# Start-up load order, a separate bias semaphore, and one shared tail order for the ScalarE and VectorE work of the first two slots

A Trainium2 kernel in raw Bass, reviewed for correctness before it was run.

## The reference

~~~python
import numpy as np
import jax
import jax.numpy as jnp
def _softmax(x, axis=-1):
    return jax.nn.softmax(x, axis=axis)
def _gelu(x):
    return jax.nn.gelu(x, approximate=True)
def _silu(x):
    return jax.nn.silu(x)
def _sigmoid(x):
    return jax.nn.sigmoid(x)
def _layernorm(x, axis=-1, eps=1e-5):
    m = jnp.mean(x, axis=axis, keepdims=True)
    v = jnp.var(x, axis=axis, keepdims=True)
    return (x - m) / jnp.sqrt(v + eps)
def _scatter_add(tgt, idx, src, axis=0):
    return tgt.at[idx].add(src)
def _segment_sum(src, seg, n):
    return jax.ops.segment_sum(src, seg, n)
kernel_name = 'mk_adj_preln_d1_adj_1024_567e30'
def setup_inputs(seed: int = 0):
    np.random.seed(seed)
    _w = jnp.asarray
    def _rec_inputs():
        import jax
        import jax.numpy as jnp
        _gk = jax.random.key(seed)
        x = -0.0003929 + 0.9999 * jax.random.normal(jax.random.fold_in(_gk, 1), (32, 512, 1024), jnp.float32)
        _a = jax.random.bernoulli(jax.random.fold_in(_gk, 2), 0.0625, (512, 512))
        _a = jnp.logical_or(_a, jnp.swapaxes(_a, -1, -2))
        _a = jnp.logical_or(_a, jnp.eye(512, dtype=bool))
        _af = _a.astype(jnp.float32)
        _af = _af * jax.random.uniform(jax.random.fold_in(_gk, 3), (512, 512), jnp.float32, 0.05, 0.198159)
        adj = _af
        return x, adj
    x, adj = _rec_inputs()
    def _L0_gnn_setup():
        import jax, jax.numpy as jnp
        import numpy as np
        NEG_SLOPE = 0.01
        key = jax.random.key(seed)
        k1, k2, k3, k4, k5 = jax.random.split(key, 5)
        B, C, N, O = (32, 512, 1024, 512)
        x = jax.random.normal(k1, (B, C, N), dtype=jnp.float32)
        wq = jax.random.normal(k2, (C,), dtype=jnp.float32) * (1.0 / np.sqrt(C))
        wk = jax.random.normal(k3, (C,), dtype=jnp.float32) * (1.0 / np.sqrt(C))
        wm = jax.random.normal(k4, (O, C), dtype=jnp.float32) * (1.0 / np.sqrt(C))
        bm = jax.random.normal(k5, (O,), dtype=jnp.float32) * 0.01
        return {'x': x, 'wq': wq, 'wk': wk, 'wm': wm, 'bm': bm}
    _L0_gnn_all = _L0_gnn_setup()
    _L0_gnn_in = {k: v for k, v in _L0_gnn_all.items() if k in ('wq', 'wk', 'bm', )}
    del _L0_gnn_all
    return {
        "x": x,
        "adj": adj,
        "L0_gnn_wq": _L0_gnn_in["wq"],
        "L0_gnn_wk": _L0_gnn_in["wk"],
        "L0_gnn_bm": _L0_gnn_in["bm"],
    }
def reference(x, adj, L0_gnn_wq, L0_gnn_wk, L0_gnn_bm):
    import jax
    import jax.numpy as jnp
    def _L0_gnn_ref(x, wq, wk, wm, bm):
        import jax, jax.numpy as jnp
        import numpy as np
        NEG_SLOPE = 0.01
        q = jnp.einsum('c,bcn->bn', wq, x)
        k = jnp.einsum('c,bcn->bn', wk, x)
        scores = q[:, None, :] + k[:, :, None]
        scores = jnp.where(scores > 0, scores, NEG_SLOPE * scores)
        att = jax.nn.softmax(scores, axis=-1)
        agg = jnp.einsum('bcn,bmn->bcm', x, att)
        out = jnp.einsum('oc,bcm->bom', wm, agg) + bm[None, :, None]
        return jax.nn.relu(out)
    h = jnp.maximum(_layernorm(x, axis=-1), 0.0)
    x = x + _L0_gnn_ref(h, L0_gnn_wq, L0_gnn_wk, adj, L0_gnn_bm)
    return x
_drawn_inputs = setup_inputs
def setup_inputs(seed=0):
    import zlib
    import numpy as np
    out = dict(_drawn_inputs(seed))
    spreads = {}
    factors = {'L0_gnn_wq': 8.0, 'L0_gnn_wk': 8.0, 'L0_gnn_bm': 8.0}
    for name, (base, spread) in spreads.items():
        noise = np.random.default_rng([zlib.crc32(name.encode()), seed]).standard_normal(out[name].shape)
        drawn = base * np.exp(spread * noise) if base else spread * noise
        out[name] = jnp.asarray(drawn.astype(out[name].dtype))
    for name, factor in factors.items():
        out[name] = (out[name] * factor).astype(out[name].dtype)
    return out
~~~

## The kernel before

This version passed the check below.

~~~python
import concourse.bass as bass
from concourse import mybir
from contextlib import ExitStack
def preln_graph_attention_kernel(
    nc: bass.Bass,
    x: bass.AP,
    adj: bass.AP,
    wq: bass.AP,
    wk: bass.AP,
    bm: bass.AP,
    out: bass.AP,
):
    f32, f16, bf16, u32 = mybir.dt.float32, mybir.dt.float16, mybir.dt.bfloat16, mybir.dt.uint32
    ALU = mybir.AluOpType
    ACT = mybir.ActivationFunctionType
    AX = mybir.AxisListType
    NB, C, N = x.shape
    O = adj.shape[0]
    P = 128
    CT, OT, NT = C // P, O // P, N // P
    MH = 512
    HALVES = N // MH
    GROUPS = HALVES * OT
    XS = 3
    OB = 4
    WC = O + 2
    WB = WC // 2
    EPS = 1e-5
    SLOPE = 0.01
    ATT_SCALE = 2.0 ** 15
    Z_CAP = 80.0
    MIN_SCALE = 2.0 ** -120
    EXPONENT_BITS = 0x7F800000
    q_dram = nc.dram_tensor("q_row", [N], f32).ap()
    ab_dram = nc.dram_tensor("ab_rows", [2, N], f32).ap()
    ctx = ExitStack()
    with ctx:
        def sb(name, shape, dt):
            return ctx.enter_context(nc.sbuf_tensor(name, shape, dt))
        def sem(name):
            return ctx.enter_context(nc.semaphore(name))
        x_sb = sb("x_sb", [P, XS, CT, N], f32)
        h_sb = sb("h_sb", [P, 2, CT, N], f16)
        y_sb = sb("y_sb", [P, 2, 2, NT, WC], f16)
        att_sb = sb("att_sb", [P, 2, 2, NT, N], f16)
        w_sb = sb("w_sb", [P, 2, CT, WC], f16)
        rows = sb("rows", [P, 2, N], f32)
        xn = sb("xn", [P, 2, N], f32)
        att_a = sb("att_a", [P, 2, N], f32)
        att_f = sb("att_f", [P, 2, N], f32)
        unused = sb("unused", [P, 2, N], bf16)
        stats = sb("stats", [P, CT, 2, 6], f32)
        mean_var = sb("mean_var", [P, CT, 2], f32)
        var_eps = sb("var_eps", [P, CT], f32)
        minus_half = sb("minus_half", [P, CT], f32)
        minus_one = sb("minus_one", [P, CT], f32)
        three_halves = sb("three_halves", [P, CT], f32)
        eps = sb("eps", [P, CT], f32)
        rs0 = sb("rs0", [P, CT], f32)
        rs1 = sb("rs1", [P, CT], f32)
        rs2 = sb("rs2", [P, CT], f32)
        rs3 = sb("rs3", [P, CT], f32)
        rstd = sb("rstd", [P, CT], f32)
        shift = sb("shift", [P, CT], f32)
        qk_col = sb("qk_col", [P, 2, 2, NT], f32)
        qmax = sb("qmax", [P, 3], f32)
        z_col = sb("z_col", [P, 2, NT], f32)
        r_col = sb("r_col", [P, NT], f32)
        e_col = sb("e_col", [P, 2, NT], f32)
        den = sb("den", [P, NT], f32)
        rden = sb("rden", [P, NT], f32)
        ab_col = sb("ab_col", [P, 2, NT], f32)
        bias = sb("bias", [P, OT], f32)
        out_scale = sb("out_scale", [P, OT], f32)
        qk_scale = sb("qk_scale", [P, 2], f32)
        prep = att_sb[:, 0, :, :, :].rearrange("p a t m -> p (a t m)").bitcast(f32)
        adj_f = prep[:, 0:OT * C].rearrange("p (o c) -> p o c", o=OT)
        adj_s = prep[:, OT * C:2 * OT * C].rearrange("p (o c) -> p o c", o=OT)
        qk_all = prep[:, 2 * OT * C:2 * OT * C + 2 * C].rearrange("p (j c) -> p j c", j=2)
        at = 2 * OT * C + 2 * C
        ident = prep[:, at:at + P]
        qk_w = prep[:, at + P:at + P + 2 * CT].rearrange("p (j c) -> p j c", j=2)
        qk_ws = prep[:, at + P + 8:at + P + 8 + 2 * CT].rearrange("p (j c) -> p j c", j=2)
        amax = prep[:, at + P + 16:at + P + 22]
        amax_g = prep[:, at + P + 24:at + P + 30]
        pow2 = prep[:, at + P + 32:at + P + 38]
        inv2 = prep[:, at + P + 40:at + P + 46]
        h_one = att_sb[:, 1, :, 0:CT, :]
        psY = ctx.enter_context(nc.psum_tensor("psY", [P, 2, 2, 512], f32))
        psO = ctx.enter_context(nc.psum_tensor("psO", [P, OB, MH], f32))
        x_loaded = [[sem(f"x_loaded{o}_{p}") for p in range(2)] for o in range(CT)]
        x_stored = [sem(f"x_stored{o}") for o in range(OT)]
        s_adj = [sem(f"adj_loaded{o}") for o in range(OT)]
        s_w = sem("vectors_loaded")
        s_prep = sem("prep_step")
        s_ident = sem("ident_ready")
        s_const = sem("const_ready")
        s_wT = sem("adj_transposed")
        s_whi = sem("w_hi_ready")
        s_w_ready = sem("w_ready")
        s_stats = sem("stats_ready")
        s_mv = sem("mean_var_ready")
        s_rs = sem("rstd_step")
        s_rstd = sem("rstd_ready")
        s_xn = sem("xn_ready")
        s_hhi = sem("h_hi_ready")
        s_h = sem("h_ready")
        s_ydone = sem("y_done")
        s_yhi = sem("y_hi_ready")
        s_y = sem("y_ready")
        s_qk = sem("qk_ready")
        s_qout = sem("q_in_dram")
        s_qbc = sem("q_spread")
        s_qmax = sem("qmax_step")
        s_z = sem("z_step")
        s_e = sem("e_ready")
        s_den = sem("den_ready")
        s_rden = sem("rden_ready")
        s_ab = sem("ab_ready")
        s_about = sem("ab_in_dram")
        s_abbc = sem("ab_spread")
        s_qk0 = sem("qk_done")
        s_a = sem("att_a_ready")
        s_af = sem("att_f_ready")
        s_ahi = sem("att_hi_ready")
        s_att = sem("att_ready")
        s_odone = sem("out_done")
        s_relu = sem("relu_ready")
        s_added = sem("residual_added")
        block = ctx.enter_context(nc.Block())
        def slots(eng, slot):
            for s in (-1, 0, 1):
                slot(s, s % 2)
            with eng.Fori(0, (NB - 4) // 2) as i:
                for par in range(2):
                    slot(eng.snap(2 * i + (2 + par)), par)
            for s in (NB - 2, NB - 1):
                slot(s, s % 2)
        def ahead(s):
            return NB - 1 - s if isinstance(s, int) else 2
        def is_slot(s, *which):
            return isinstance(s, int) and s in which
        def tiles_before(b):
            return 0 if is_slot(b, 0, 1) else NT if is_slot(b, NB - 1) else NT // 2
        def steps_before_y(s, t):
            if tiles_before(s) > 0:
                return 1
            return 0 if t < (6 if is_slot(s, 0) else 2) else 3
        def x_tile(b, o, lo=0, hi=N):
            if isinstance(b, int):
                return x_sb[:, b % XS, o, lo:hi]
            return x_sb[:, bass.ds(b, 1), o, lo:hi]
        def x_slot(eng, b):
            return b if isinstance(b, int) else eng.snap(b % XS)
        def h_of(b):
            return h_one if is_slot(b, 1) else h_sb
        def flat(b, ap):
            return ap if isinstance(b, int) else ap.rearrange("p (a n) -> p a n", a=1)
        @block.sync
        def _(sp):
            for o in range(OT):
                sp.dma_start(adj_f[:, o, :], adj[o * P:(o + 1) * P, :]).then_inc(s_adj[o], 16)
            def load_x(b, par, stored):
                xs = x_slot(sp, b)
                for o in range(CT):
                    if not is_slot(b, *range(XS)):
                        sp.wait_ge(x_stored[o], stored)
                    src = x[b, o * P:(o + 1) * P, :] if isinstance(b, int) else \
                        x[bass.ds(b, 1), o * P:(o + 1) * P, :].rearrange("b p n -> p b n")
                    sp.dma_start(x_tile(xs, o), src).then_inc(x_loaded[o][par], 16)
            load_x(0, 0, 0)
            load_x(1, 1, 0)
            sp.wait_ge(s_mv, 1)
            load_x(2, 0, 0)
            def slot(s, par):
                xs = None if is_slot(s, -1) else x_slot(sp, s)
                if ahead(s) >= 2 and not is_slot(s, -1, 0):
                    load_x(s + 2, par, s * 16)
                if ahead(s) >= 1:
                    sp.wait_ge(s_qk, s + 2)
                    sp.dma_start(q_dram.rearrange("(p t) -> p t", t=NT), qk_col[:, 1 - par, 0, :]).then_inc(s_qout, 16)
                    if not is_slot(s, -1):
                        sp.wait_ge(s_att, (s + 1) * NT)
                        sp.nop(nofuse=True)
                    sp.wait_ge(s_qout, (s + 2) * 16)
                    sp.dma_start(rows[:, 0, :], q_dram.rearrange("(a n) -> a n", a=1).broadcast_to([P, N]))\
                      .then_inc(s_qbc, 16)
                    sp.wait_ge(s_ab, s + 2)
                    sp.dma_start(ab_dram.rearrange("j (p t) -> p j t", t=NT), ab_col[:, :, :]).then_inc(s_about, 16)
                    sp.wait_ge(s_about, (s + 2) * 16)
                    sp.dma_start(rows[:, :, :],
                                 ab_dram.rearrange("(a j) n -> a j n", a=1).broadcast_to([P, 2, N]))\
                      .then_inc(s_abbc, 16)
                if not is_slot(s, -1):
                    for o in range(OT):
                        sp.wait_ge(s_added, s * GROUPS + (CT + GROUPS - OT + o + 1))
                        dst = out[s, o * P:(o + 1) * P, :] if isinstance(s, int) else \
                            out[bass.ds(s, 1), o * P:(o + 1) * P, :].rearrange("b p n -> p b n")
                        sp.dma_start(dst, x_tile(xs, o)).then_inc(x_stored[o], 16)
            slots(sp, slot)
            for o in range(OT):
                sp.wait_ge(x_stored[o], 16 * NB)
        @block.gpsimd
        def _(pool):
            nc.gpsimd.memset(ident, 0.0).then_inc(s_ident, 1)
            nc.gpsimd.memset(minus_half[:, :], -0.5)
            nc.gpsimd.memset(minus_one[:, :], -1.0)
            nc.gpsimd.memset(three_halves[:, :], 1.5)
            nc.gpsimd.memset(eps[:, :], EPS).then_inc(s_const, 1)
            pool.wait_ge(s_ident, 1)
            nc.gpsimd.affine_select(out=ident, in_=ident, compare_op=ALU.not_equal, fill=1.0, base=0,
                                    pattern=[[-1, P]], channel_multiplier=1).then_inc(s_ident, 1)
            pool.wait_ge(s_const, 1)
            def inverse_root(b):
                STEPS = 8
                pool.wait_ge(s_mv, b + 1)
                nc.gpsimd.tensor_tensor(var_eps[:, :], mean_var[:, :, 1], eps[:, :], ALU.add).then_inc(s_rs, 1)
                pool.wait_ge(s_rs, b * STEPS + 1)
                nc.gpsimd.tensor_tensor(rs0[:, :], var_eps[:, :], minus_half[:, :], ALU.pow).then_inc(s_rs, 1)
                pool.wait_ge(s_rs, b * STEPS + 2)
                nc.gpsimd.tensor_tensor(rs1[:, :], var_eps[:, :], rs0[:, :], ALU.mult).then_inc(s_rs, 1)
                pool.wait_ge(s_rs, b * STEPS + 3)
                nc.gpsimd.tensor_tensor(rs2[:, :], rs1[:, :], rs0[:, :], ALU.mult).then_inc(s_rs, 1)
                pool.wait_ge(s_rs, b * STEPS + 4)
                nc.gpsimd.tensor_tensor(rs3[:, :], rs2[:, :], minus_half[:, :], ALU.mult).then_inc(s_rs, 1)
                pool.wait_ge(s_rs, b * STEPS + 5)
                nc.gpsimd.tensor_tensor(rs1[:, :], rs3[:, :], three_halves[:, :], ALU.add).then_inc(s_rs, 1)
                pool.wait_ge(s_rs, b * STEPS + 6)
                nc.gpsimd.tensor_tensor(rstd[:, :], rs1[:, :], rs0[:, :], ALU.mult).then_inc(s_rs, 1)
                pool.wait_ge(s_rs, b * STEPS + 7)
                nc.gpsimd.tensor_tensor(rs3[:, :], mean_var[:, :, 0], rstd[:, :], ALU.mult).then_inc(s_rs, 1)
                pool.wait_ge(s_rs, b * STEPS + 8)
                nc.gpsimd.tensor_tensor(shift[:, :], rs3[:, :], minus_one[:, :], ALU.mult).then_inc(s_rstd, 1)
            inverse_root(0)
            def slot(s, par):
                if ahead(s) >= 2:
                    inverse_root(s + 2)
            slots(pool, slot)
        @block.scalar
        def _(act):
            for j, w in enumerate((wq, wk)):
                act.dma_start(qk_all[:, j, :], w.rearrange("(a c) -> a c", a=1).broadcast_to([P, C])).then_inc(s_w, 16)
            for j, w in enumerate((wq, wk)):
                act.dma_start(qk_w[:, j, :], w.rearrange("(t p) -> p t", p=P), allow_slow_non_contiguous=True)\
                   .then_inc(s_w, 16)
            act.dma_start(bias[:, :], bm.rearrange("(t p) -> p t", p=P), allow_slow_non_contiguous=True)\
               .then_inc(s_w, 16)
            for c in range(CT):
                act.wait_ge(s_wT, CT)
                nc.scalar.activation(w_sb[:, 0, c, 0:O], psO[:, c, :], ACT.Copy).then_inc(s_whi, 1)
            def h_hi(b, o, xs):
                if o == 0:
                    act.wait_ge(s_rstd, b + 1)
                if not is_slot(b, 0, 1):
                    act.wait_ge(s_h, b * CT + (o - 1))
                    nc.scalar.activation(flat(b, xn[:, o % 2, :]), x_tile(xs, o), ACT.Identity,
                                         bias=shift[:, o:o + 1], scale=rstd[:, o:o + 1]).then_inc(s_xn, 1)
                nc.scalar.activation(flat(b, h_of(b)[:, 0, o, :]), x_tile(xs, o), ACT.Relu,
                                     bias=shift[:, o:o + 1], scale=rstd[:, o:o + 1]).then_inc(s_hhi, 1)
            def exps(b, par):
                q = qk_col[:, par, 0, :]
                act.wait_ge(s_z, b * 2 + 2)
                nc.scalar.activation(rows[:, 1, :], rows[:, 0, :], ACT.Exp, bias=qmax[:, 2:3], scale=SLOPE)
                nc.scalar.activation(r_col[:, :], z_col[:, 1, :], ACT.Exp)
                nc.scalar.activation(rows[:, 0, :], rows[:, 0, :], ACT.Exp, bias=qmax[:, 1:2]).then_inc(s_e, 1)
                nc.scalar.activation(e_col[:, 0, :], q, ACT.Exp, bias=qmax[:, 1:2])
                nc.scalar.activation(e_col[:, 1, :], q, ACT.Exp, bias=qmax[:, 2:3], scale=SLOPE).then_inc(s_e, 1)
            def att_a_part(b, par, t):
                if t == 0:
                    act.wait_ge(s_e, b * 2 + 2)
                    act.wait_ge(s_abbc, b * 16 + 16)
                if not (is_slot(b, 0) and t < 2):
                    act.wait_ge(s_af, b * NT + (t - 1))
                nc.scalar.activation(att_a[:, t % 2, :], rows[:, 0, :], ACT.Copy,
                                     scale=e_col[:, 0, t:t + 1]).then_inc(s_a, 1)
            def att_hi(b, par, t):
                act.wait_ge(s_af, b * NT + (t + 1))
                nc.scalar.activation(att_sb[:, par, 0, t, :], att_f[:, t % 2, :], ACT.Copy).then_inc(s_ahi, 1)
            def att_steps(b, par, lo, hi):
                for t in range(lo, hi, 2):
                    for step in (att_a_part, att_hi):
                        for u in (t, t + 1):
                            step(b, par, u)
                            yield
            def y_hi(b, par, t):
                act.wait_ge(s_ydone, b * NT + (t + 1))
                nc.scalar.activation(y_sb[:, par, 0, t, :].rearrange("p (j c) -> p j c", j=2),
                                     psY[:, t % 2, :, 0:WB], ACT.Copy).then_inc(s_yhi, 1)
            def relu(s, g):
                act.wait_ge(s_odone, s * GROUPS + (g + 1))
                nc.scalar.activation(psO[:, g % OB, :], psO[:, g % OB, :], ACT.Relu,
                                     bias=bias[:, g % OT:g % OT + 1],
                                     scale=out_scale[:, g % OT:g % OT + 1]).then_inc(s_relu, 1)
            for o in range(CT):
                h_hi(0, o, 0)
            def slot(s, par):
                if is_slot(s, -1):
                    for t in range(NT):
                        y_hi(0, 0, t)
                        if t == 3:
                            exps(0, 0)
                        if 3 <= t < 3 + CT:
                            h_hi(1, t - 3, 1)
                    return
                steps = att_steps(s, par, tiles_before(s), NT)
                for t in range(NT if ahead(s) >= 1 else 0):
                    for _ in range(steps_before_y(s, t)):
                        next(steps, None)
                    y_hi(s + 1, 1 - par, t)
                for _ in steps:
                    pass
                xs = x_slot(act, s + 2) if ahead(s) >= 2 else None
                if is_slot(s, 0, 1):
                    if s == 1:
                        exps(2, 0)
                    for g in range(4):
                        relu(s, g)
                    if s == 0:
                        exps(1, 1)
                    for o in range(CT):
                        h_hi(s + 2, o, xs)
                    relu(s, 4)
                else:
                    relu(s, 0)
                    if ahead(s) >= 1:
                        exps(s + 1, 1 - par)
                    relu(s, 1)
                    if ahead(s) >= 2:
                        h_hi(s + 2, 0, xs)
                        h_hi(s + 2, 1, xs)
                    relu(s, 2)
                    if ahead(s) >= 2:
                        h_hi(s + 2, 2, xs)
                        h_hi(s + 2, 3, xs)
                    relu(s, 3)
                    relu(s, 4)
                if ahead(s) >= 1:
                    steps = att_steps(s + 1, 1 - par, 0, tiles_before(s + 1))
                    for _ in range(4):
                        next(steps, None)
                    relu(s, 5)
                    for _ in steps:
                        pass
                else:
                    relu(s, 5)
                relu(s, 6)
                relu(s, 7)
            slots(act, slot)
        @block.vector
        def _(dve):
            def layer_stats(b, par, o, xs):
                dve.wait_ge(x_loaded[o][par], b * 8 + (16 - 8 * par))
                for j in range(2):
                    step = nc.vector.bn_stats(stats[:, o, j, :], x_tile(xs, o, j * 512, (j + 1) * 512))
                if o < CT - 1:
                    return
                step.then_inc(s_stats, 1)
                dve.wait_ge(s_stats, b + 1)
                dve.nop(nofuse=True)
                for o in range(CT):
                    step = nc.vector.bn_aggr(mean_var[:, o, :], stats[:, o, :, :].rearrange("p a b -> p (a b)"))
                step.then_inc(s_mv, 1)
            def layer_norm(b, o):
                if o == 0:
                    dve.wait_ge(s_rstd, b + 1)
                if not (b == 0 and o < 2):
                    dve.wait_ge(s_h, b * CT + (o - 1))
                nc.vector.tensor_scalar(xn[:, o % 2, :], x_tile(b, o), mean_var[:, o, 0:1], rstd[:, o:o + 1],
                                        ALU.subtract, ALU.mult).then_inc(s_xn, 1)
            def h_lo(b, o):
                dve.wait_ge(s_xn, b * CT + (o + 1))
                dve.wait_ge(s_hhi, b * CT + (o + 1))
                nc.vector.scalar_tensor_tensor(h_of(b)[:, 1, o, :], xn[:, o % 2, :], 0.0,
                                               h_of(b)[:, 0, o, :], ALU.max, ALU.subtract).then_inc(s_h, 1)
            for o in range(OT):
                dve.wait_ge(s_adj[o], 16)
                nc.vector.reduce_max(amax[:, o:o + 1], adj_f[:, o, :], AX.X, apply_absolute_value=True)
            dve.wait_ge(s_w, 16 * 5)
            for j in range(2):
                step = nc.vector.reduce_max(amax[:, OT + j:OT + j + 1], qk_all[:, j, :], AX.X,
                                            apply_absolute_value=True)
            step.then_inc(s_prep, 1)
            dve.wait_ge(s_prep, 1)
            nc.vector.tensor_scalar(amax_g, amax, MIN_SCALE, None, ALU.max).then_inc(s_prep, 1)
            dve.wait_ge(s_prep, 2)
            nc.vector.tensor_scalar(pow2.bitcast(u32), amax_g.bitcast(u32), EXPONENT_BITS, None,
                                    ALU.bitwise_and).then_inc(s_prep, 1)
            dve.wait_ge(s_prep, 3)
            nc.vector.reciprocal(inv2, pow2).then_inc(s_prep, 1)
            nc.vector.tensor_scalar(out_scale[:, :], pow2[:, 0:OT], 1.0 / ATT_SCALE, None, ALU.mult)
            nc.vector.tensor_copy(qk_scale[:, :], pow2[:, OT:OT + 2])
            dve.wait_ge(s_prep, 4)
            for o in range(OT):
                nc.vector.tensor_scalar(adj_s[:, o, :], adj_f[:, o, :], inv2[:, o:o + 1], None, ALU.mult)
            for j in range(2):
                step = nc.vector.tensor_scalar(qk_ws[:, j, :], qk_w[:, j, :], inv2[:, OT + j:OT + j + 1], None,
                                               ALU.mult)
            step.then_inc(s_prep, 1)
            dve.wait_ge(s_prep, 5)
            w_vec = [w_sb[:, i, :, O:WC].rearrange("p c j -> p j c") for i in range(2)]
            nc.vector.tensor_copy(w_vec[0], qk_ws).then_inc(s_prep, 1)
            layer_stats(0, 0, 0, 0)
            dve.wait_ge(s_prep, 6)
            nc.vector.tensor_tensor(w_vec[1], qk_ws, w_vec[0], ALU.subtract)
            for o in range(1, CT):
                layer_stats(0, 0, o, 0)
            for c in range(CT):
                dve.wait_ge(s_whi, c + 1)
                nc.vector.tensor_tensor(w_sb[:, 1, c, 0:O], psO[:, c, :], w_sb[:, 0, c, 0:O], ALU.subtract)\
                  .then_inc(s_added, 1)
            for o in (0, 2):
                for step in (layer_norm, h_lo):
                    step(0, o)
                    step(0, o + 1)
            def y_lo(b, par, t):
                dve.wait_ge(s_yhi, b * NT + (t + 1))
                if not is_slot(b, 0):
                    step = nc.vector.tensor_tensor(qk_col[:, par, :, t], psY[:, t % 2, 1, WB - 2:WB],
                                                   qk_scale[:, :], ALU.mult)
                    if t == NT - 1:
                        step.then_inc(s_qk, 1)
                nc.vector.tensor_tensor(y_sb[:, par, 1, t, :].rearrange("p (j c) -> p j c", j=2),
                                        psY[:, t % 2, :, 0:WB],
                                        y_sb[:, par, 0, t, :].rearrange("p (j c) -> p j c", j=2),
                                        ALU.subtract).then_inc(s_y, 1)
            def q_max(b, par):
                dve.wait_ge(s_qbc, b * 16 + 16)
                nc.vector.reduce_max(qmax[:, 0:1], rows[:, 0, :], AX.X).then_inc(s_qmax, 1)
                dve.wait_ge(s_qmax, b + 1)
                nc.vector.tensor_scalar(z_col[:, 0, :], qk_col[:, par, 1, :], qmax[:, 0:1], 1.0 - SLOPE,
                                        ALU.add, ALU.mult).then_inc(s_z, 1)
                nc.vector.tensor_scalar(qmax[:, 1:2], qmax[:, 0:1], -1.0, None, ALU.mult)
                nc.vector.tensor_scalar(qmax[:, 2:3], qmax[:, 0:1], -SLOPE, None, ALU.mult)
                dve.wait_ge(s_z, b * 2 + 1)
                nc.vector.tensor_scalar(z_col[:, 1, :], z_col[:, 0, :], Z_CAP, None, ALU.min).then_inc(s_z, 1)
            def denominator(b, t):
                if t == 0:
                    dve.wait_ge(s_e, b * 2 + 1)
                if not (is_slot(b, 0) and t < 2):
                    dve.wait_ge(s_den, b * NT + (t - 1))
                nc.vector.scalar_tensor_tensor(unused[:, t % 2, :], rows[:, 0, :], r_col[:, t:t + 1],
                                               rows[:, 1, :], ALU.mult, ALU.max,
                                               accum_out=den[:, t:t + 1]).then_inc(s_den, 1)
            def a_and_b(b):
                dve.wait_ge(s_den, b * NT + NT)
                nc.vector.reciprocal(rden[:, :], den[:, :]).then_inc(s_rden, 1)
                dve.wait_ge(s_rden, b + 1)
                nc.vector.tensor_scalar(ab_col[:, 1, :], rden[:, :], ATT_SCALE, None, ALU.mult)
                nc.vector.scalar_tensor_tensor(ab_col[:, 0, :], rden[:, :], ATT_SCALE, r_col[:, :],
                                               ALU.mult, ALU.mult).then_inc(s_ab, 1)
            def att_sum(b, par, t):
                if t == 0:
                    dve.wait_ge(s_e, b * 2 + 2)
                dve.wait_ge(s_a, b * NT + (t + 1))
                if not (is_slot(b, 0) and t < 2):
                    dve.wait_ge(s_att, b * NT + (t - 1))
                nc.vector.scalar_tensor_tensor(att_f[:, t % 2, :], rows[:, 1, :], e_col[:, 1, t:t + 1],
                                               att_a[:, t % 2, :], ALU.mult, ALU.max).then_inc(s_af, 1)
            def att_lo(b, par, t):
                dve.wait_ge(s_ahi, b * NT + (t + 1))
                nc.vector.tensor_tensor(att_sb[:, par, 1, t, :], att_f[:, t % 2, :],
                                        att_sb[:, par, 0, t, :], ALU.subtract).then_inc(s_att, 1)
            def att_steps(b, par, lo, hi):
                for t in range(lo, hi, 2):
                    for step in (att_sum, att_lo):
                        for u in (t, t + 1):
                            step(b, par, u)
                            yield
            def add(s, g, xs):
                half, o = divmod(g, OT)
                dve.wait_ge(s_relu, s * GROUPS + (g + 1))
                xt = x_tile(xs, o, half * MH, (half + 1) * MH)
                nc.vector.tensor_tensor(xt, flat(s, psO[:, g % OB, :]), xt, ALU.add).then_inc(s_added, 1)
            def slot(s, par):
                if is_slot(s, -1):
                    dve.wait_ge(s_qk0, 1)
                    for j in range(2):
                        step = nc.vector.tensor_scalar(qk_col[:, 0, j, :], psO[:, OB - 1, j:2 * NT:2],
                                                       qk_scale[:, j:j + 1], None, ALU.mult)
                    step.then_inc(s_qk, 1)
                    for t in range(NT):
                        y_lo(0, 0, t)
                        if t < 2:
                            layer_stats(1, 1, 2 * t, 1)
                            layer_stats(1, 1, 2 * t + 1, 1)
                        elif t == 2:
                            q_max(0, 0)
                        elif t < 7:
                            step = (h_lo, layer_norm)[t % 2]
                            for o in range(2):
                                step(1, (t - 3) // 2 * 2 + o)
                    return
                steps = att_steps(s, par, tiles_before(s), NT)
                for t in range(NT if ahead(s) >= 1 else 0):
                    if is_slot(s, 0):
                        if t < 4:
                            denominator(0, 2 * t)
                            denominator(0, 2 * t + 1)
                        elif t == 4:
                            a_and_b(0)
                        if t in (4, 5):
                            layer_stats(2, 0, 2 * (t - 4), 2)
                            layer_stats(2, 0, 2 * (t - 4) + 1, 2)
                    for _ in range(steps_before_y(s, t)):
                        next(steps, None)
                    y_lo(s + 1, 1 - par, t)
                for _ in steps:
                    pass
                xs = x_slot(dve, s)
                if ahead(s) >= 2 and not is_slot(s, 0):
                    xs2 = x_slot(dve, s + 2)
                    for o in range(CT):
                        layer_stats(s + 2, par, o, xs2)
                if is_slot(s, 0):
                    for g in range(4):
                        add(s, g, xs)
                    q_max(1, 1)
                    for t in range(NT):
                        denominator(1, t)
                        if 1 <= t <= CT:
                            h_lo(2, t - 1)
                    a_and_b(1)
                    add(s, 4, xs)
                    for g in range(5, GROUPS):
                        add(s, g, xs)
                    return
                if ahead(s) >= 1:
                    q_max(s + 1, 1 - par)
                if is_slot(s, 1):
                    for t in range(2):
                        denominator(2, t)
                    for g in range(4):
                        add(1, g, xs)
                    for t in range(2, NT):
                        denominator(2, t)
                    a_and_b(2)
                    h_lo(3, 0)
                    h_lo(3, 1)
                else:
                    add(s, 0, xs)
                    if ahead(s) >= 1:
                        for t in range(NT // 2):
                            denominator(s + 1, t)
                    add(s, 1, xs)
                    if ahead(s) >= 1:
                        for t in range(NT // 2, NT):
                            denominator(s + 1, t)
                        a_and_b(s + 1)
                    add(s, 2, xs)
                    if ahead(s) >= 2:
                        h_lo(s + 2, 0)
                        h_lo(s + 2, 1)
                    add(s, 3, xs)
                if ahead(s) >= 2:
                    h_lo(s + 2, 2)
                    h_lo(s + 2, 3)
                if ahead(s) >= 1:
                    steps = att_steps(s + 1, 1 - par, 0, tiles_before(s + 1))
                    for g in (4, 5):
                        for _ in range(4):
                            next(steps, None)
                        add(s, g, xs)
                    for _ in steps:
                        pass
                else:
                    add(s, 4, xs)
                    add(s, 5, xs)
                add(s, 6, xs)
                add(s, 7, xs)
            slots(dve, slot)
        @block.tensor
        def _(pe):
            pe.wait_ge(s_ident, 2)
            pe.wait_ge(s_prep, 5)
            for c in range(CT):
                for o in range(OT):
                    step = nc.tensor.transpose(psO[:, c, o * P:(o + 1) * P], adj_s[:, o, c * P:(c + 1) * P], ident)
                step.then_inc(s_wT, 1)
            pe.wait_ge(s_added, CT)
            def y_gemm(b, par):
                for t in range(NT):
                    if not (is_slot(b, 0) and t < 2):
                        pe.wait_ge(s_y, b * NT + (t - 1))
                    for c in range(CT):
                        if t == 0:
                            pe.wait_ge(s_h, b * CT + (c + 1))
                        for n, (hp, wp) in enumerate(((0, 0), (0, 1), (1, 0))):
                            for j in range(2):
                                step = nc.tensor.matmul(psY[:, t % 2, j, 0:WB], h_of(b)[:, hp, c, t:N:NT],
                                                        w_sb[:, wp, c, j * WB:(j + 1) * WB],
                                                        start=(c == 0 and n == 0), stop=(c == CT - 1 and n == 2))
                    step.then_inc(s_ydone, 1)
            def out_part(s, par, g, t):
                half, o = divmod(g, OT)
                if t == 0:
                    pe.wait_ge(s_added, s * GROUPS + (g + 1))
                if g == 0:
                    pe.wait_ge(s_y, s * NT + (t + 1))
                    pe.wait_ge(s_att, s * NT + (t + 1))
                for n, (yp, ap) in enumerate(((0, 0), (0, 1), (1, 0))):
                    step = nc.tensor.matmul(psO[:, g % OB, :], y_sb[:, par, yp, t, o * P:(o + 1) * P],
                                            att_sb[:, par, ap, t, half * MH:(half + 1) * MH],
                                            start=(t == 0 and n == 0), stop=(t == NT - 1 and n == 2))
                if t == NT - 1:
                    step.then_inc(s_odone, 1)
            def out_gemm(s, par):
                if tiles_before(s) == 0:
                    for t in range(NT):
                        for g in range(OT):
                            out_part(s, par, g, t)
                for g in range(OT if tiles_before(s) == 0 else 0, GROUPS):
                    for t in range(NT):
                        out_part(s, par, g, t)
            for c in range(CT):
                pe.wait_ge(s_h, c + 1)
            for t in range(NT):
                for c in range(CT):
                    for n, (hp, wp) in enumerate(((0, 0), (0, 1), (1, 0))):
                        step = nc.tensor.matmul(psO[:, OB - 1, 2 * t:2 * t + 2], h_sb[:, hp, c, t:N:NT],
                                                w_sb[:, wp, c, O:WC],
                                                start=(c == 0 and n == 0), stop=(c == CT - 1 and n == 2))
            step.then_inc(s_qk0, 1)
            def slot(s, par):
                if ahead(s) >= 1:
                    y_gemm(s + 1, 1 - par)
                if is_slot(s, 0):
                    pe.wait_ge(s_qk, 1)
                if not is_slot(s, -1):
                    out_gemm(s, par)
            slots(pe, slot)
_INS = ['x', 'adj', 'L0_gnn_wq', 'L0_gnn_wk', 'L0_gnn_bm']
def kernel(**inputs):
    import numpy as _np
    import concourse.bacc as _bacc
    from concourse import mybir as _mybir
    from concourse.bass_utils import run_bass_kernel_spmd as _run
    nc = _bacc.Bacc("TRN2", target_bir_lowering=False, num_devices=1)
    arrays, args = {}, []
    for name in _INS:
        a = _np.ascontiguousarray(inputs[name])
        arrays[f"in_{name}_dram"] = a
        args.append(nc.dram_tensor(f"in_{name}_dram", a.shape, _mybir.dt.from_np(a.dtype), kind="ExternalInput").ap())
    shape = _np.shape(inputs['x'])
    args.append(nc.dram_tensor("out_0_dram", shape, _mybir.dt.float32, kind="ExternalOutput").ap())
    preln_graph_attention_kernel(nc, *args)
    r = _run(nc, [arrays], core_ids=[0])
    return r.results[0]["out_0_dram"]
~~~

## The change

The change shortens start-up by interleaving the first x tile with the adjacency loads and running its layer-norm statistics between the adjacency maxima. The bias vector gets its own semaphore, so VectorE no longer waits for it. The special tails of slots 0 and 1 are folded into the steady-state order of relu, exponentials, normalisation, denominators and residual adds. Slot 1 keeps two differences: six denominators run ahead of its first add, and ScalarE runs `exps(2, 0)` before `relu(1, 0)`.

~~~diff
--- before.py
+++ after.py
@@ -91,8 +91,9 @@
         x_loaded = [[sem(f"x_loaded{o}_{p}") for p in range(2)] for o in range(CT)]
         x_stored = [sem(f"x_stored{o}") for o in range(OT)]
         s_adj = [sem(f"adj_loaded{o}") for o in range(OT)]
         s_w = sem("vectors_loaded")
+        s_bias = sem("bias_loaded")
         s_prep = sem("prep_step")
         s_ident = sem("ident_ready")
         s_const = sem("const_ready")
         s_wT = sem("adj_transposed")
@@ -157,19 +158,24 @@
         def flat(b, ap):
             return ap if isinstance(b, int) else ap.rearrange("p (a n) -> p a n", a=1)
         @block.sync
         def _(sp):
-            for o in range(OT):
+            def load_adj(o):
                 sp.dma_start(adj_f[:, o, :], adj[o * P:(o + 1) * P, :]).then_inc(s_adj[o], 16)
-            def load_x(b, par, stored):
+            def load_x(b, par, stored, tiles=range(CT)):
                 xs = x_slot(sp, b)
-                for o in range(CT):
+                for o in tiles:
                     if not is_slot(b, *range(XS)):
                         sp.wait_ge(x_stored[o], stored)
                     src = x[b, o * P:(o + 1) * P, :] if isinstance(b, int) else \
                         x[bass.ds(b, 1), o * P:(o + 1) * P, :].rearrange("b p n -> p b n")
                     sp.dma_start(x_tile(xs, o), src).then_inc(x_loaded[o][par], 16)
-            load_x(0, 0, 0)
+            load_adj(0)
+            load_adj(1)
+            load_x(0, 0, 0, [0])
+            load_adj(2)
+            load_adj(3)
+            load_x(0, 0, 0, range(1, CT))
             load_x(1, 1, 0)
             sp.wait_ge(s_mv, 1)
             load_x(2, 0, 0)
             def slot(s, par):
@@ -243,9 +249,10 @@
             for j, w in enumerate((wq, wk)):
                 act.dma_start(qk_w[:, j, :], w.rearrange("(t p) -> p t", p=P), allow_slow_non_contiguous=True)\
                    .then_inc(s_w, 16)
             act.dma_start(bias[:, :], bm.rearrange("(t p) -> p t", p=P), allow_slow_non_contiguous=True)\
-               .then_inc(s_w, 16)
+               .then_inc(s_bias, 16)
+            act.wait_ge(s_bias, 16)
             for c in range(CT):
                 act.wait_ge(s_wT, CT)
                 nc.scalar.activation(w_sb[:, 0, c, 0:O], psO[:, c, :], ACT.Copy).then_inc(s_whi, 1)
             def h_hi(b, o, xs):
@@ -309,32 +316,25 @@
                     y_hi(s + 1, 1 - par, t)
                 for _ in steps:
                     pass
                 xs = x_slot(act, s + 2) if ahead(s) >= 2 else None
-                if is_slot(s, 0, 1):
-                    if s == 1:
-                        exps(2, 0)
-                    for g in range(4):
-                        relu(s, g)
-                    if s == 0:
-                        exps(1, 1)
-                    for o in range(CT):
-                        h_hi(s + 2, o, xs)
-                    relu(s, 4)
+                if is_slot(s, 1):
+                    exps(2, 0)
+                    relu(1, 0)
                 else:
                     relu(s, 0)
                     if ahead(s) >= 1:
                         exps(s + 1, 1 - par)
-                    relu(s, 1)
-                    if ahead(s) >= 2:
-                        h_hi(s + 2, 0, xs)
-                        h_hi(s + 2, 1, xs)
-                    relu(s, 2)
-                    if ahead(s) >= 2:
-                        h_hi(s + 2, 2, xs)
-                        h_hi(s + 2, 3, xs)
-                    relu(s, 3)
-                    relu(s, 4)
+                relu(s, 1)
+                if ahead(s) >= 2:
+                    h_hi(s + 2, 0, xs)
+                    h_hi(s + 2, 1, xs)
+                relu(s, 2)
+                if ahead(s) >= 2:
+                    h_hi(s + 2, 2, xs)
+                    h_hi(s + 2, 3, xs)
+                relu(s, 3)
+                relu(s, 4)
                 if ahead(s) >= 1:
                     steps = att_steps(s + 1, 1 - par, 0, tiles_before(s + 1))
                     for _ in range(4):
                         next(steps, None)
@@ -374,9 +374,11 @@
                                                h_of(b)[:, 0, o, :], ALU.max, ALU.subtract).then_inc(s_h, 1)
             for o in range(OT):
                 dve.wait_ge(s_adj[o], 16)
                 nc.vector.reduce_max(amax[:, o:o + 1], adj_f[:, o, :], AX.X, apply_absolute_value=True)
-            dve.wait_ge(s_w, 16 * 5)
+                if o == 2:
+                    layer_stats(0, 0, 0, 0)
+            dve.wait_ge(s_w, 16 * 4)
             for j in range(2):
                 step = nc.vector.reduce_max(amax[:, OT + j:OT + j + 1], qk_all[:, j, :], AX.X,
                                             apply_absolute_value=True)
             step.then_inc(s_prep, 1)
@@ -398,12 +400,12 @@
             step.then_inc(s_prep, 1)
             dve.wait_ge(s_prep, 5)
             w_vec = [w_sb[:, i, :, O:WC].rearrange("p c j -> p j c") for i in range(2)]
             nc.vector.tensor_copy(w_vec[0], qk_ws).then_inc(s_prep, 1)
-            layer_stats(0, 0, 0, 0)
+            layer_stats(0, 0, 1, 0)
             dve.wait_ge(s_prep, 6)
             nc.vector.tensor_tensor(w_vec[1], qk_ws, w_vec[0], ALU.subtract)
-            for o in range(1, CT):
+            for o in range(2, CT):
                 layer_stats(0, 0, o, 0)
             for c in range(CT):
                 dve.wait_ge(s_whi, c + 1)
                 nc.vector.tensor_tensor(w_sb[:, 1, c, 0:O], psO[:, c, :], w_sb[:, 0, c, 0:O], ALU.subtract)\
@@ -510,48 +512,27 @@
                 if ahead(s) >= 2 and not is_slot(s, 0):
                     xs2 = x_slot(dve, s + 2)
                     for o in range(CT):
                         layer_stats(s + 2, par, o, xs2)
-                if is_slot(s, 0):
-                    for g in range(4):
-                        add(s, g, xs)
-                    q_max(1, 1)
-                    for t in range(NT):
-                        denominator(1, t)
-                        if 1 <= t <= CT:
-                            h_lo(2, t - 1)
-                    a_and_b(1)
-                    add(s, 4, xs)
-                    for g in range(5, GROUPS):
-                        add(s, g, xs)
-                    return
+                early = 6 if is_slot(s, 1) else 0
                 if ahead(s) >= 1:
                     q_max(s + 1, 1 - par)
-                if is_slot(s, 1):
-                    for t in range(2):
-                        denominator(2, t)
-                    for g in range(4):
-                        add(1, g, xs)
-                    for t in range(2, NT):
-                        denominator(2, t)
-                    a_and_b(2)
-                    h_lo(3, 0)
-                    h_lo(3, 1)
-                else:
-                    add(s, 0, xs)
-                    if ahead(s) >= 1:
-                        for t in range(NT // 2):
-                            denominator(s + 1, t)
+                    for t in range(early):
+                        denominator(s + 1, t)
+                add(s, 0, xs)
+                if ahead(s) >= 1:
+                    for t in range(early, NT):
+                        denominator(s + 1, t)
+                        if t == 3:
+                            add(s, 1, xs)
+                    a_and_b(s + 1)
+                if ahead(s) < 1 or early > 3:
                     add(s, 1, xs)
-                    if ahead(s) >= 1:
-                        for t in range(NT // 2, NT):
-                            denominator(s + 1, t)
-                        a_and_b(s + 1)
-                    add(s, 2, xs)
-                    if ahead(s) >= 2:
-                        h_lo(s + 2, 0)
-                        h_lo(s + 2, 1)
-                    add(s, 3, xs)
+                add(s, 2, xs)
+                if ahead(s) >= 2:
+                    h_lo(s + 2, 0)
+                    h_lo(s + 2, 1)
+                add(s, 3, xs)
                 if ahead(s) >= 2:
                     h_lo(s + 2, 2)
                     h_lo(s + 2, 3)
                 if ahead(s) >= 1:
~~~

## The check

The check is the build for the chip, then a run in the instruction-level simulator with its race detector on. The run must end, and the outputs must be finite and agree with the reference within bounds. The ways it can end:

A. it passes
B. a data race: two accesses to the same memory (SBUF, PSUM or DRAM) that nothing orders, a PSUM bank conflict among them
C. a semaphore race: a wait that different increments can meet, or an increment or clear that is not ordered with a wait and can change what the wait sees
D. deadlock or hang: instructions wait on each other for ever, whether the build finds the cycle, the simulator stops, or the run times out
E. NaN or inf turns up in an output or on the way
F. wrong values: finite, but they differ from the reference by more than the check allows
G. a read of memory that was never written or still holds another tile's data, or an access out of bounds
H. the build refuses the kernel: no space, an operand or instruction that the hardware rules do not allow, or a check of the builder such as low-precision accumulation
I. the chip stops the program with an error

## The review, before the run

Constants: NB=32, CT=OT=4, NT=8, GROUPS=8, OB=4.

**Start-up semaphores.** `s_w` now receives four DMAs, 64 in all, and `dve.wait_ge(s_w, 16 * 4)` asks for exactly that. `bias` is read only by ScalarE's `relu`, and ScalarE itself runs `act.wait_ge(s_bias, 16)` first. Safe.

**Reordered loads.** Sync issues adj 0, adj 1, x0 tile 0, adj 2, adj 3, then the rest without blocking. VectorE waits for adj 0..2, x0 tile 0, then adj 3, so no cycle arises. The x0 and x2 loads share `x_loaded[o][0]`. `sp.wait_ge(s_mv, 1)` still holds x2 back until all four waits for 16 have passed.

**Statistics.** Tiles 0, 1, 2 and 3 of batch 0 each run once: in the adjacency loop, after `w_vec[0]`, and in `range(2, CT)`. Only tile 3 increments `s_stats` and reaches `s_mv`, so their counts are unchanged. `stats` has a separate area per tile.

**Slot 0, the riskiest place.**
- ScalarE: relu 0, exps(1), relu 1, h_hi(2,0..1), relu 2, h_hi(2,2..3), relu 3..7.
- VectorE: q_max(1), add 0, den 0..3, add 1, den 4..7, a_and_b(1), add 2, h_lo(2,0..1), add 3, h_lo(2,2..3), add 4..7.
- `exps(1)` needs `s_z` 4, from q_max(1), which waits only for `s_qbc` 32. Sync reaches that after `s_qk` 2 and `s_att` 8, both from before the tail.
- h_hi(2,0..1) need `s_h` 7 and 8, from slot -1. h_hi(2,2..3) need 9 and 10, from h_lo(2,0..1), which VectorE runs before add 3. No cycle.
- Removing the `return` adds `att_steps(1, 1, 0, 0)`, which is empty because `tiles_before(1)` is 0. Adds 4..7 each run once.

**Slot 1.**
- `early` is 6: q_max(2), den 0..5, add 0, den 6..7, a_and_b(2), add 1. The loop starts at 6, so `t == 3` never fires there; `early > 3` supplies add 1 exactly once.
- ScalarE runs exps(2) before relu 0, so the early denominators get `s_e` 5 without needing an add.
- h_hi(3,0..1) need `s_h` 11 and 12, from slot 0. h_hi(3,2..3) need 13 and 14, from h_lo(3,0..1) before add 3.
- att_a(2) needs `s_abbc` 48, hence a_and_b(2), which precedes it.

**Other slots.** With `early` 0, add 1 follows den 3 as before. In the last slot `ahead(s) < 1` gives adds 0..3 in order. Loop slots are identical to the old code.

**PSUM banks.** Group g waits for `s_added >= s*8+g+1`. With the four initial increments this is the add of group g-4, in the same bank. Adds and relus remain in order 0..7, so counting stays exact. ScalarE and VectorE touch a bank in turn through `s_relu`.

**`rows`.** The next q spread waits for `s_att` 8(s+1), covering the attention readers. The a/b spread waits for `s_ab`, which follows all denominators through `s_den`.

**Small columns.** `e_col`, `r_col` and `qmax` are rewritten only after VectorE has consumed the previous attention, by the chains through `s_e` and `s_z`.

**`h_sb`, `xn`, `rstd`.** h_hi(2) and h_hi(3) overwrite `h_sb` after ScalarE has waited for the last `s_ydone` of the previous user. `xn` is guarded by `s_h`. inverse_root(3) follows layer_stats(3), which comes after h_lo(2,3) and its `s_hhi` wait.

**`h_one` and `att_sb`.** Attention for batch 1 still begins in slot 1 behind y_hi(2), hence after y_gemm(1). Attention for batch 2 follows relu(0,7), hence after out_gemm(0).

**x slots.** load_x(3) waits for slot 0's stores; these wait for `s_added` 9..12, the adds of groups 4..7.

**Numerics and shapes.** No operand, dtype or formula changes.

The place deserving least trust is the slot 0/1 tail with its `early` split; the enumeration closes it.

A 93%, B 2%, C 1%, D 2%, E 0.3%, F 0.5%, G 0.5%, H 0.5%, I 0.2%.

Forecast: A.

## The result

The version passed the check.

## Which parts matter

Each of these was run through the same check:

- the change without its part at lines 247 to 247 (from `.then_inc(s_w, 16)`) of the kernel before: failed with a semaphore race ("SemaphoreRace: DVE (I-1271) waits for semaphore $116 vectors_loaded >= 64, which can be met by Activation (I-591) (incremented it to 16), Activation (I-592) (incremented it to 32), Activation (I-593) (incremented it to 48), Activation (I-594) (incremented it to 64) and also by Activation (I-592) (incremented it to 32), Activation (I-593) (incremented it to 48), Activation (I-594) (incremented it to 64), Activation (I-595) (incremented it to 80): on hardware the wait may pass after either.")
- the change without its part at lines 378 to 378 (from `dve.wait_ge(s_w, 16 * 5)`) of the kernel before: deadlocked ("DeadlockException: Deadlock detected! / simulate(): machine quiescent with 73 timeline(s) still parked — deadlock: /   core 0 I-1269: parked on SemWait { wait: SyncWait { sync_type: semaphore, id: 116, ant_name: Some("vectors_loaded"), wait_mode: sem_ge_imm, wait_value: Some(80), wait_reg: None }, receive_overhead_ns: 7 }")

## Why

**The bias semaphore and the `s_w` wait.** This is the only place where runs with a part left out decide. After the change, four DMAs increment `s_w`: two broadcasts into `qk_all` and two loads into `qk_w`. That makes 4 × 16 = 64, and `dve.wait_ge(s_w, 16 * 4)` asks for the full sum, so every transfer has landed when it passes. The fifth transfer, into `bias`, increments `s_bias`. ScalarE, whose `relu` is the reader of `bias`, waits with `act.wait_ge(s_bias, 16)` before any of its compute.

The two edits hold only together. With the bias load left on `s_w`, the wait for 64 could be met by two different sets of four DMAs, and the tool reported a semaphore race naming `vectors_loaded >= 64`. With the old wait for `16 * 5` kept, the total stops at 64 and the simulator deadlocked with a wait for 80 parked.

In that deadlock the waiter is VectorE, before its `reduce_max` over `qk_all`. ScalarE has already issued all four increments of `s_w`, and no increment remains to come. TensorE's `pe.wait_ge(s_prep, 5)` stands behind VectorE, and ScalarE's wait on `s_wT` stands behind TensorE.

**Start-up order.** Sync issues its loads up to x batch 1 without waiting, so VectorE's alternation of adjacency and x tile 0 cannot close a cycle. `x_loaded[0][0]` serves every even batch, first 0 and then 2. `sp.wait_ge(s_mv, 1)` still separates these two, because `s_mv` rises only after VectorE has passed all four waits for 16. Each tile of batch 0 gets its statistics once, and tile 3 stays last, so the single increment of `s_stats` covers all four. Loading batch 2 before that wait would let other increments meet the wait for 16 (not run).

**Slot 0 tail.** `exps(1, 1)` now stands after relu 0. It waits for `s_z` 4, hence `q_max(1, 1)`, hence `s_qbc` 32. Sync reaches that spread on `s_qk` 2 and `s_att` 8, both produced before the tails, so no add of slot 0 is needed. `h_hi(2, 2..3)` wait for `s_h` 9 and 10, which VectorE gives before add 3. Without the `return`, the attention steps for batch 1 are empty, since `tiles_before(1)` is 0, and adds 4 to 7 run once each.

**Slot 1 tail.** `early` is 6, so denominators 0 to 5 precede add 0, and denominator 0 waits for `s_e` 5. ScalarE runs `exps(2, 0)` before `relu(1, 0)`. If `exps` stood after relu 4, a cycle would close: relu 4 waits for output group 4, which waits for `s_added` 13, which is add 0, and add 0 stands behind denominator 0 (not run).

The loop from 6 never sees `t == 3`; `if ahead(s) < 1 or early > 3:` supplies add 1. Without it, add 2 would raise `s_added` to the 14 that group 5 asks for while bank 1 still held an unadded result (not run).

**Banks.** Group g waits for `s_added` at least 8s + g + 1. With the four start-up increments this is, for g of 4 or more, the add of group g − 4, in the same bank; for a smaller g it is the add of group g + 4 of the slot before, and in slot 0 the start-up subtraction that read that bank. Adds stay in order, so the count names the right add.

**Not settled.** No run left out a part of the two tails or the load order. That they hold rests on the passing run and on the counts above. No run shows whether the new order is faster.

## On a chip

The pass leaves open whether start-up and the first two slots are in fact faster on a chip; nothing shown measures it. The order in which the loads arrive may also differ there, but the Trainium skill's page "DMA: Bandwidth & Descriptors" says that a DMA's data has landed once its full increment is in, and the changed waits ask for full sums.

## The review in hindsight

The forecast was right. For the part that the runs test, the deciding step was the count: "`s_w` now receives four DMAs, 64 in all, and `dve.wait_ge(s_w, 16 * 4)` asks for exactly that." Both failing runs are the two ways of breaking that equality, one with too many increments and one with too few.

For the tails, the decision came from writing out both engines' orders slot by slot and giving each wait its number, including the check that `early > 3` supplies add 1 exactly once. The passing run agrees with this, but no run isolates it.

The review does not spell out that the two edits depend on each other, though its equality implies it. It names the tail as the place of least trust; the shown runs do not test the tail, so they neither support nor refute that choice. They show that leaving out either half of the semaphore split fails the check.

## What to carry to other kernels

When one DMA is moved off a shared semaphore, recount every wait on the old one: a value above all that will ever arrive parks for ever, and a value below the sum of the increments in flight can be met by different transfers. Both happened here when half of the edit was left out. Check that every engine that reads the moved transfer's data is ordered behind its new semaphore.
